# A change to a kernel

A Trainium2 kernel in raw Bass. Each change is traced through the code before it is run; then its result is given, and at the end why.

## The inputs

The reference program's inputs, by name, type and shape:

~~~text
x: float32 [16, 256, 256]
ctx_1024: float32 [16, 77, 256]
L0_xattn_Wq: float32 [256, 256]
L0_xattn_bq: float32 [256]
L0_xattn_Wk: float32 [256, 256]
L0_xattn_bk: float32 [256]
L0_xattn_Wv: float32 [256, 256]
L0_xattn_bv: float32 [256]
L0_xattn_Wo: float32 [256, 256]
L0_xattn_bo: float32 [256]
L0_ffn_gate_w: float32 [8, 256]
L0_ffn_lb_bias: float32 [8]
L0_ffn_w1: float32 [8, 256, 256]
L0_ffn_w2: float32 [8, 256, 256]
L0_ffn_cfc: float32 [256, 256]
L0_ffn_cproj: float32 [256, 256]
~~~

## The kernel

This version passes the check below. Parts that the changes do not touch are left out, as marked.

~~~python
from contextlib import ExitStack
import concourse.bass as bass
import numpy as np
from concourse import mybir
F32 = mybir.dt.float32
BF16 = mybir.dt.bfloat16
I32 = mybir.dt.int32
U32 = mybir.dt.uint32
ALU = mybir.AluOpType
ACT = mybir.ActivationFunctionType
AX = mybir.AxisListType
P = 128
NK = 77
NH = 16
DH = 16
D = 256
KC = D // P
T = 2
TOK = T * P
E = 8
SW = 80
ROUNDS = 4
SPARE = 18
BANK = 512
SB = 3
ORDER = (8, 0, 1, 2, 3, 4, 5, 6, 7)
EXPERTS = E + 1
LN_EPS = 1e-5
class Signal:
    def __init__(self, sem, per):
        self.sem, self.per = sem, per
    def at(self, b, k=None):
        k = self.per if k is None else max(k, 0)
        value = (b + 1) * self.per + k
        return max(value, 0) if isinstance(value, int) else value
def xattn_moe_kernel(nc, x, ctx_in, wq, wk, wv, wo, bq, bk, bv, bo, gate_w, lb_bias, w1, w2, cfc, cproj,
                     ident_in, head_of_in, iota_in, keep_in, inv_k_in, out):
    NB = x.shape[0]
    sw_dram = nc.dram_tensor("sw_scratch", [E, TOK], F32, kind="Internal").ap()
    with ExitStack() as stack:
        def sb(name, shape, dt=F32):
            return stack.enter_context(nc.sbuf_tensor(name, shape, dt))
        def ps(name, shape):
            return stack.enter_context(nc.psum_tensor(name, shape, F32))
        signals = []
        def sig(name, per=1):
            signals.append(Signal(stack.enter_context(nc.semaphore(name)), per))
            return signals[-1]
        def plain(name):
            return stack.enter_context(nc.semaphore(name))
        wq_sb, wk_sb, wv_sb, wo_sb = (sb(n, [P, KC, D]) for n in ("wq_sb", "wk_sb", "wv_sb", "wo_sb"))
        w1_sb = sb("w1_sb", [P, E + 1, KC, D])
        w2_sb = sb("w2_sb", [P, E + 1, KC, D])
        gate_sb = sb("gate_sb", [P, KC, E])
        bq_sb, bk_sb = sb("bq_sb", [P, KC]), sb("bk_sb", [P, KC])
        bv_sb = sb("bv_sb", [NK, D])
        bo_sb = sb("bo_sb", [P, D])
        lb_sb = sb("lb_sb", [P, E])
        ident = sb("ident", [P, P])
        head_of = sb("head_of", [P, 8])
        iota = sb("iota", [P, E])
        keep = sb("keep", [P, NH * 8])
        inv_k = sb("inv_k", [P, NH * 8])
        ones = sb("ones", [P, 1])
        half_pow, neg_half_pow = sb("half_pow", [P, T * E]), sb("neg_half_pow", [P, T])
        x_sb = sb("x_sb", [P, 2, T, D])
        ctx_sb = sb("ctx_sb", [NK, D])
        ctxT = sb("ctxT", [P, KC, NK])
        kT = sb("kT", [P, KC, NK])
        k_diag = sb("k_diag", [P, KC, 8, NK])
        v_pad = sb("v_pad", [NK, 2, NH, 2 * DH])
        ln_stats, ln_mv, ln_rstd = sb("ln_stats", [P, T, 6]), sb("ln_mv", [P, T, 2]), sb("ln_rstd", [P, T])
        ln_veps, ln_minus, ln_shift = (sb(f"ln_{n}", [P, T]) for n in ("veps", "minus", "shift"))
        xn = sb("xn", [P, T, D])
        xnT = sb("xnT", [P, KC, TOK])
        qT = sb("qT", [P, KC, TOK])
        S = sb("S", [P, 2, T, NH, NK])
        top8 = sb("top8", [P, T, NH, 8])
        csum = sb("csum", [P, T, NH * 8])
        bounds = sb("bounds", [P, T, NH * 8])
        tau = sb("tau", [P, 2, T, NH])
        over = sb("over", [P, 2, T, NH, NK])
        attn = sb("attn", [P, T, NH, NK])
        signs = sb("signs", [P, 2, T, NH, SW], BF16)
        fold_a, fold_b = sb("fold_a", [P, T, NH, SW // 2], BF16), sb("fold_b", [P, T * NH, SW // 4], BF16)
        fsum, den = sb("fsum", [P, T * NH]), sb("den", [P, T * NH])
        rden, step = sb("rden", [P, T * NH]), sb("step", [P, T * NH])
        spare_f, spare_n, spare_r = (sb(f"spare_{n}", [P, T * NH]) for n in "fnr")
        tol, asum, unsettled = (sb(n, [P, T * NH]) for n in ("tol", "asum", "unsettled"))
        unsettled_any = sb("unsettled_any", [P, 1])
        unsettled_count = sb("unsettled_count", [1, 1], I32)
        attnT = sb("attnT", [NK, T, NH, P])
        OT = sb("OT", [P, KC, TOK])
        xb = sb("xb", [P, 2, T, D])
        x1 = sb("x1", [P, 2, T, D])
        f_stats, f_mv, f_rstd = sb("f_stats", [P, T, 6]), sb("f_mv", [P, T, 2]), sb("f_rstd", [P, T])
        f_veps, f_minus, f_shift = (sb(f"f_{n}", [P, T]) for n in ("veps", "minus", "shift"))
        x1n = sb("x1n", [P, T, D])
        x1nT = sb("x1nT", [P, 2, KC, TOK])
        biased, best = sb("biased", [P, T, E]), sb("best", [P, T, 8])
        best_at, best_f = sb("best_at", [P, T, 8], U32), sb("best_f", [P, T, 2])
        first, chosen = sb("first", [P, T, E]), sb("chosen", [P, T, E])
        sigm, wsel = sb("sigm", [P, T, E]), sb("wsel", [P, T, E])
        wsum, wrec, wnorm = sb("wsum", [P, T]), sb("wrec", [P, T]), sb("wnorm", [P, T, E])
        sw = sb("sw", [P, T, E])
        swT = sb("swT", [E, TOK])
        sw_all = sb("sw_all", [P, 2, E, TOK])
        g = sb("g", [P, 2, KC, TOK])
        hid = sb("hid", [P, 2, KC, TOK])
        y = sb("y", [P, T, D])
        s_ps = ps("s_ps", [P, SB, BANK])
        h_ps = ps("h_ps", [P, 2, KC, TOK])
        y_ps = ps("y_ps", [P, T, D])
        m_ps = ps("m_ps", [P, 2, BANK])
        w_att, w_ffn, consts, spare_step = (plain(n) for n in ("w_att_loaded", "w_ffn_loaded", "consts_set",
                                                               "spare_step"))
        x_loaded = [plain(f"x_loaded_{p}") for p in range(2)]
        ctx_loaded = sig("ctx_loaded", 16)
        sw_stored, sw_spread, out_stored = sig("sw_stored", 16), sig("sw_spread", 16), sig("out_stored", 16)
        ctxT_done, ctxT_taken = sig("ctxT_done"), sig("ctxT_taken")
        k_done, k_taken = sig("k_done"), sig("k_taken")
        v_done, v_taken = sig("v_done"), sig("v_taken", 2)
        xT_done, xT_taken = sig("xT_done", T), sig("xT_taken", T)
        q_done, q_taken = sig("q_done", KC), sig("q_taken", KC)
        o_done, o_taken = sig("o_done", T), sig("o_taken", T)
        count_done, count_taken = sig("count_done"), sig("count_taken")
        wo_done, x1_done = sig("wo_done", T), sig("x1_done", T)
        x1T_done, x1T_taken = sig("x1T_done", T), sig("x1T_taken", T)
        logits_done, logits_sigm = sig("logits_done"), sig("logits_sigm")
        swT_done, swT_taken = sig("swT_done"), sig("swT_taken")
        k_diag_ready = sig("k_diag_ready")
        s_done, s_taken = sig("s_done", T), sig("s_taken", T)
        veps_ready, rstd_ready, shift_ready = sig("veps_ready", T), sig("rstd_ready"), sig("shift_ready")
        xn_ready = sig("xn_ready", T)
        ln_chain = sig("ln_chain", 2 * T)
        top_chain = sig("top_chain", 3 * T)
        tau_first, tau_ready = sig("tau_first", T), sig("tau_ready", ROUNDS)
        over_ready, relu_done, sign_done = (sig(n, ROUNDS * T) for n in ("over_ready", "relu_done", "sign_done"))
        f_summed, signs_folded = sig("f_summed", ROUNDS * T), sig("signs_folded", ROUNDS * T)
        attn_over, attn_ready, attn_summed = (sig(n, T) for n in ("attn_over", "attn_ready", "attn_summed"))
        newton_chain = sig("newton_chain", 4 * ROUNDS)
        check_chain, unsettled_known, attn_checked = sig("check_chain", 4), sig("unsettled_known"), sig("attn_checked")
        aT_done, aT_taken = sig("aT_done", 4 * T), sig("aT_taken", 4 * T)
        xb_ready = sig("xb_ready")
        f_chain, f_veps_ready = sig("f_chain", 2 * T), sig("f_veps_ready", T)
        f_rstd_ready, f_shift_ready, x1n_ready = sig("f_rstd_ready"), sig("f_shift_ready"), sig("x1n_ready", T)
        gate_chain, w_ready, sw_ready = sig("gate_chain", 10), sig("w_ready"), sig("sw_ready")
        l1_done, gated, hid_ready, l2_done = (sig(n, EXPERTS) for n in ("l1_done", "gated", "hid_ready", "l2_done"))
        y_ready = sig("y_ready", T)
        def x_loads(b):
            return 8 * b + 16
        def rt(r, t):
            return r * T + t + 1
        def row(ap, n):
            return ap.rearrange("(a n) -> a n", a=1).broadcast_to([n, ap.shape[0]])
        def chunked(w):
            return w.rearrange("(k p) n -> p k n", p=P)
        waits_stood = {e: plain(f"waits_stood_{n}") for n, e in
                       (("dve", mybir.EngineType.DVE), ("sp", mybir.EngineType.SP))}
        def stand(eng):
            eng.sem_inc(waits_stood[eng.engine], 1)
        block = stack.enter_context(nc.Block())
        N_ATT_LOADS = 4 + 10
        N_CONSTS = 6
        def turns(eng, turn, first=None):
            if first is not None:
                first()
            turn(0, 0, 1, new=True)
            turn(1, 1, 0, new=True, mid=True)
            turn(2, 0, 1, new=True, mid=True, late=True)
            with eng.Fori(3, NB - 1, 2) as b:
                turn(b, 1, 0, new=True, mid=True, late=True, old=True)
                turn(b + 1, 0, 1, new=True, mid=True, late=True, old=True)
            turn(NB - 1, 1, 0, new=True, mid=True, late=True, old=True, ahead=False)
            turn(NB, 0, 1, mid=True, late=True, old=True)
            turn(NB + 1, 1, 0, late=True, old=True)
            turn(NB + 2, 0, 1, old=True)
        @block.sync
        def _(sp):
            def load_context(b):
                sp.wait_ge(ctxT_done.sem, ctxT_done.at(b - 1))
                stand(sp)
                sp.dma_start(ctx_sb[:], ctx_in[b]).then_inc(ctx_loaded.sem, 16)
            def load_x(b, p):
                sp.wait_ge(xn_ready.sem, xn_ready.at(b - 2))
                stand(sp)
                sp.wait_ge(xb_ready.sem, xb_ready.at(b - 2))
                stand(sp)
                sp.dma_start(x_sb[:, p], x[b].rearrange("(t p) d -> p t d", p=P)).then_inc(x_loaded[p], 16)
            def spread_weights(f, p):
                sp.wait_ge(swT_taken.sem, swT_taken.at(f))
                stand(sp)
                sp.dma_start(sw_dram[:], swT[:]).then_inc(sw_stored.sem, 16)
                sp.wait_ge(sw_stored.sem, sw_stored.at(f))
                stand(sp)
                sp.wait_ge(gated.sem, gated.at(f - 2))
                stand(sp)
                sp.dma_start(sw_all[:, p],
                             sw_dram.rearrange("(a e) n -> a (e n)", a=1).broadcast_to([P, E * TOK])
                             ).then_inc(sw_spread.sem, 16)
            def store(f):
                sp.wait_ge(y_ready.sem, y_ready.at(f))
                stand(sp)
                sp.dma_start(out[f].rearrange("(t p) d -> p t d", p=P), y[:]).then_inc(out_stored.sem, 16)
            def turn(b, p, q, new=False, late=False, old=False):
                if new:
                    load_context(b + 1)
                    load_x(b + 2, p)
                if late:
                    spread_weights(b - 2, p)
                if old:
                    store(b - 3)
            sp.dma_start(ctx_sb[:], ctx_in[0]).then_inc(ctx_loaded.sem, 16)
            sp.dma_start(x_sb[:, 0], x[0].rearrange("(t p) d -> p t d", p=P)).then_inc(x_loaded[0], 16)
            for dst, src in ((wk_sb, wk), (wv_sb, wv), (wq_sb, wq), (wo_sb, wo)):
                sp.dma_start(dst[:], chunked(src)).then_inc(w_att, 16)
            sp.dma_start(x_sb[:, 1], x[1].rearrange("(t p) d -> p t d", p=P)).then_inc(x_loaded[1], 16)
            turn(0, 0, 1, new=True)
            turn(1, 1, 0, new=True)
            turn(2, 0, 1, new=True, late=True)
            with sp.Fori(3, NB - 3, 2) as b:
                turn(b, 1, 0, new=True, late=True, old=True)
                turn(b + 1, 0, 1, new=True, late=True, old=True)
            turn(NB - 3, 1, 0, new=True, late=True, old=True)
            load_context(NB - 1)
            for b in range(NB - 2, NB + 3):
                turn(b, b % 2, 1 - b % 2, late=b < NB + 2, old=True)
            sp.wait_ge(out_stored.sem, out_stored.at(NB - 1))
        @block.gpsimd
        def _(pool):
            for s in signals:
                pool.sem_inc(s.sem, s.per)
            pool.sem_inc(x_loaded[1], 8)
            for t, v in ((ones, 1.0), (half_pow, 0.5), (neg_half_pow, -0.5)):
                pool.memset(t[:], v).then_inc(consts, 1)
            pool.wait_ge(w_att, 16 * N_ATT_LOADS)
            pool.dma_start(w1_sb[:, 0:E], w1.rearrange("e (k p) n -> p e k n", p=P)).then_inc(w_ffn, 16)
            pool.dma_start(w1_sb[:, E], chunked(cfc)).then_inc(w_ffn, 16)
            pool.dma_start(w2_sb[:, 0:E], w2.rearrange("e (k p) n -> p e k n", p=P)).then_inc(w_ffn, 16)
            pool.dma_start(w2_sb[:, E], chunked(cproj)).then_inc(w_ffn, 16)
            pool.dma_start(gate_sb[:], chunked(gate_w)).then_inc(w_ffn, 16)
            pool.wait_ge(consts, N_CONSTS)
            def new_rstd(b):
                pool.wait_ge(veps_ready.sem, veps_ready.at(b))
                pool.wait_ge(xn_ready.sem, xn_ready.at(b - 1))
                pool.tensor_tensor(ln_rstd[:], ln_veps[:], neg_half_pow[:], ALU.pow).then_inc(rstd_ready.sem, 1)
                pool.wait_ge(rstd_ready.sem, rstd_ready.at(b))
                pool.tensor_tensor(ln_shift[:], ln_minus[:], ln_rstd[:], ALU.mult).then_inc(shift_ready.sem, 1)
            def new_keys(b):
                pool.wait_ge(k_taken.sem, k_taken.at(b))
                pool.wait_ge(s_done.sem, s_done.at(b - 1))
                pool.tensor_tensor(k_diag[:],
                                   kT[:].rearrange("p c (o k) -> p c o k", o=1).broadcast_to([P, KC, 8, NK]),
                                   head_of[:].rearrange("p (c h o) -> p c h o", c=1, o=1).broadcast_to([P, KC, 8, NK]),
                                   ALU.mult).then_inc(k_diag_ready.sem, 1)
            def new_residual(b, p):
                pool.wait_ge(x_loaded[p], x_loads(b))
                pool.wait_ge(x1_done.sem, x1_done.at(b - 2))
                pool.tensor_tensor(xb[:, p], x_sb[:, p],
                                   bo_sb[:].rearrange("p (o d) -> p o d", o=1).broadcast_to([P, T, D]),
                                   ALU.add).then_inc(xb_ready.sem, 1)
            def minus_tau(dst, p, t):
                return pool.tensor_tensor(dst, S[:, p, t],
                                          tau[:, p, t].rearrange("p (h o) -> p h o", o=1).broadcast_to([P, NH, NK]),
                                          ALU.subtract)
            def subtract(b, p, r, t):
                if r:
                    pool.wait_ge(tau_ready.sem, tau_ready.at(b, r))
                else:
                    pool.wait_ge(tau_first.sem, tau_first.at(b, t + 1))
                    pool.wait_ge(tau_ready.sem, tau_ready.at(b - 2))
                minus_tau(over[:, p, t], p, t).then_inc(over_ready.sem, 1)
            def mid_subtract(m, p, t):
                pool.wait_ge(tau_ready.sem, tau_ready.at(m))
                pool.wait_ge(aT_done.sem, aT_done.at(m - 1))
                minus_tau(attn[:, t], p, t).then_inc(attn_over.sem, 1)
            def late_rstd(m):
                pool.wait_ge(f_veps_ready.sem, f_veps_ready.at(m))
                pool.wait_ge(x1n_ready.sem, x1n_ready.at(m - 1))
                pool.tensor_tensor(f_rstd[:], f_veps[:], neg_half_pow[:], ALU.pow).then_inc(f_rstd_ready.sem, 1)
                pool.wait_ge(f_rstd_ready.sem, f_rstd_ready.at(m))
                pool.tensor_tensor(f_shift[:], f_minus[:], f_rstd[:], ALU.mult).then_inc(f_shift_ready.sem, 1)
            def late_weight_roots(m):
                pool.wait_ge(w_ready.sem, w_ready.at(m))
                pool.wait_ge(swT_done.sem, swT_done.at(m - 1))
                pool.tensor_tensor(sw[:].rearrange("p t e -> p (t e)"), wnorm[:].rearrange("p t e -> p (t e)"),
                                   half_pow[:], ALU.pow).then_inc(sw_ready.sem, 1)
            def turn(b, p, q, new=False, mid=False, late=False, old=False, ahead=True):
                if new:
                    new_keys(b)
                if mid:
                    for t in range(T):
                        subtract(b - 1, q, 2, t)
                if new and ahead:
                    new_rstd(b + 1)
                if mid:
                    for t in range(T):
                        subtract(b - 1, q, 3, t)
                if new:
                    for t in range(T):
                        subtract(b, p, 0, t)
                if mid:
                    for t in range(T):
                        mid_subtract(b - 1, q, t)
                if late:
                    late_rstd(b - 2)
                if new:
                    new_residual(b, p)
                    for t in range(T):
                        subtract(b, p, 1, t)
                if late:
                    late_weight_roots(b - 2)
            turns(pool, turn, lambda: new_rstd(0))
        @block.scalar
        def _(act):
            for dst, src in ((ident, ident_in), (head_of, head_of_in), (iota, iota_in), (keep, keep_in),
                             (inv_k, inv_k_in), (bq_sb, bq), (bk_sb, bk)):
                act.dma_start(dst[:], src).then_inc(w_att, 16)
            act.dma_start(bv_sb[:], row(bv, NK)).then_inc(w_att, 16)
            act.dma_start(bo_sb[:], row(bo, P)).then_inc(w_att, 16)
            act.dma_start(lb_sb[:], row(lb_bias, P)).then_inc(w_att, 16)
            act.wait_ge(w_att, 16 * N_ATT_LOADS)
            act.activation(sigm[:, 0, :], iota[:], ACT.Sigmoid)
            def pair(bank):
                return m_ps[:, bank, 0:2 * P].rearrange("p (k n) -> p k n", k=2)
            def new_norm(b, p):
                act.wait_ge(shift_ready.sem, shift_ready.at(b))
                act.wait_ge(xT_done.sem, xT_done.at(b - 1))
                for t in range(T):
                    act.activation(xn[:, t], x_sb[:, p, t], ACT.Identity, bias=ln_shift[:, t:t + 1],
                                   scale=ln_rstd[:, t:t + 1]).then_inc(xn_ready.sem, 1)
            def late_norm(m, p):
                act.wait_ge(f_shift_ready.sem, f_shift_ready.at(m))
                act.wait_ge(x1T_done.sem, x1T_done.at(m - 1))
                for t in range(T):
                    act.activation(x1n[:, t], x1[:, p, t], ACT.Identity, bias=f_shift[:, t:t + 1],
                                   scale=f_rstd[:, t:t + 1]).then_inc(x1n_ready.sem, 1)
            def new_context(b):
                act.wait_ge(ctxT_done.sem, ctxT_done.at(b))
                act.wait_ge(v_done.sem, v_done.at(b - 1))
                act.activation(ctxT[:], m_ps[:, 0, 0:KC * NK].rearrange("p (k n) -> p k n", k=KC),
                               ACT.Copy).then_inc(ctxT_taken.sem, 1)
            def new_keys(b):
                act.wait_ge(k_done.sem, k_done.at(b))
                act.wait_ge(k_diag_ready.sem, k_diag_ready.at(b - 1))
                for c in range(KC):
                    last = act.activation(kT[:, c], m_ps[:, 1, c * NK:(c + 1) * NK], ACT.Identity,
                                          bias=bk_sb[:, c:c + 1])
                last.then_inc(k_taken.sem, 1)
            def new_turned(b, t):
                act.wait_ge(q_done.sem, q_done.at(b - 1))
                act.wait_ge(xT_done.sem, xT_done.at(b, t + 1))
                act.activation(xnT[:, :, t * P:(t + 1) * P], pair(t), ACT.Copy).then_inc(xT_taken.sem, 1)
            def new_queries(b):
                act.wait_ge(s_done.sem, s_done.at(b - 1))
                for c in range(KC):
                    act.wait_ge(q_done.sem, q_done.at(b, c + 1))
                    act.activation(qT[:, c], m_ps[:, c, 0:TOK], ACT.Identity, bias=bq_sb[:, c:c + 1]
                                   ).then_inc(q_taken.sem, 1)
            def new_scores(b, p, t):
                act.wait_ge(s_done.sem, s_done.at(b, t + 1))
                act.wait_ge(attn_checked.sem, attn_checked.at(b - 2))
                flat = S[:, p, t].rearrange("p h k -> p (h k)")
                act.activation(flat[:, 0:12 * NK].rearrange("p (a n) -> p a n", a=2), s_ps[:, 0:2, 0:6 * NK],
                               ACT.Copy, scale=DH ** -0.5)
                act.activation(flat[:, 12 * NK:], s_ps[:, 2, 0:4 * NK], ACT.Copy, scale=DH ** -0.5
                               ).then_inc(s_taken.sem, 1)
            def sign_relu(b, p, r, t):
                act.wait_ge(over_ready.sem, over_ready.at(b, rt(r, t)))
                if r:
                    act.wait_ge(signs_folded.sem, signs_folded.at(b, rt(r - 1, t)))
                else:
                    act.wait_ge(signs_folded.sem, signs_folded.at(b - 2))
                act.activation(signs[:, p, t, :, 0:NK], over[:, p, t], ACT.Sign).then_inc(sign_done.sem, 1)
                act.wait_ge(sign_done.sem, sign_done.at(b, rt(r, t)))
                act.activation(over[:, p, t], over[:, p, t], ACT.Relu).then_inc(relu_done.sem, 1)
            def mid_attention(m, t):
                act.wait_ge(attn_over.sem, attn_over.at(m, t + 1))
                act.activation(attn[:, t], attn[:, t], ACT.Relu).then_inc(attn_ready.sem, 1)
            def late_product(m, t):
                for i in range(4):
                    n = 4 * t + i
                    act.wait_ge(aT_done.sem, aT_done.at(m, n + 1))
                    act.wait_ge(o_done.sem, o_done.at(m - 1, t + 1))
                    act.activation(attnT[:, t, 4 * i:4 * i + 4, :],
                                   s_ps[0:NK, n % SB, :].rearrange("p (h n) -> p h n", h=4),
                                   ACT.Copy).then_inc(aT_taken.sem, 1)
                act.wait_ge(o_done.sem, o_done.at(m, t + 1))
                act.wait_ge(wo_done.sem, wo_done.at(m - 1))
                act.activation(OT[:, :, t * P:(t + 1) * P], pair(t), ACT.Copy).then_inc(o_taken.sem, 1)
            def late_turned(m, p):
                act.wait_ge(l1_done.sem, l1_done.at(m - 2))
                for t in range(T):
                    act.wait_ge(x1T_done.sem, x1T_done.at(m, t + 1))
                    act.activation(x1nT[:, p, :, t * P:(t + 1) * P], pair(t), ACT.Copy).then_inc(x1T_taken.sem, 1)
            def late_sigmoids(m):
                act.wait_ge(logits_done.sem, logits_done.at(m))
                act.wait_ge(w_ready.sem, w_ready.at(m - 1))
                act.activation(sigm[:].rearrange("p t e -> p (t e)"), m_ps[:, 0, 0:T * E],
                               ACT.Sigmoid).then_inc(logits_sigm.sem, 1)
            def late_roots(f):
                act.wait_ge(swT_done.sem, swT_done.at(f))
                act.wait_ge(sw_stored.sem, sw_stored.at(f - 1))
                act.activation(swT[:], m_ps[0:E, 1, 0:TOK], ACT.Copy).then_inc(swT_taken.sem, 1)
            def old_shared(f):
                act.wait_ge(l1_done.sem, l1_done.at(f, 1))
                act.activation(g[:, 0], h_ps[:, 0], ACT.Relu).then_inc(gated.sem, 1)
            def old_square(f, i):
                act.wait_ge(gated.sem, gated.at(f, i + 1))
                act.wait_ge(l2_done.sem, l2_done.at(f, i - 1))
                act.activation(hid[:, i % 2], g[:, i % 2], ACT.Square).then_inc(hid_ready.sem, 1)
            def turn(b, p, q, new=False, mid=False, late=False, old=False, ahead=True):
                def square(i):
                    if old and i == 0:
                        old_shared(b - 3)
                    if old:
                        old_square(b - 3, i)
# ... lines 418 to 456 left out
                if mid:
                    mid_attention(b - 1, 1)
                square(7)
                if new and ahead:
                    new_norm(b + 1, q)
                if new:
                    sign_relu(b, p, 1, 0)
                square(8)
                if new:
                    sign_relu(b, p, 1, 1)
                if late:
                    late_roots(b - 2)
            turns(act, turn, lambda: new_norm(0, 0))
        @block.tensor
        def _(pe):
            pe.wait_ge(w_att, 16 * N_ATT_LOADS)
            pe.wait_ge(consts, N_CONSTS)
            def late_roots(f, new):
                pe.wait_ge(sw_ready.sem, sw_ready.at(f))
                pe.wait_ge(x1T_taken.sem, x1T_taken.at(f))
                if new:
                    pe.wait_ge(v_taken.sem, v_taken.at(f + 2))
                for t in range(T):
                    last = pe.transpose(m_ps[0:E, 1, t * P:(t + 1) * P], sw[:, t, :], ident[:])
                last.then_inc(swT_done.sem, 1)
            def new_context(b):
                pe.wait_ge(ctx_loaded.sem, ctx_loaded.at(b))
                pe.wait_ge(gate_chain.sem, gate_chain.at(b - 3, 1))
                for k in range(KC):
                    last = pe.transpose(m_ps[:, 0, k * NK:(k + 1) * NK], ctx_sb[:, k * P:(k + 1) * P],
                                        ident[0:NK, 0:NK])
                last.then_inc(ctxT_done.sem, 1)
            def new_keys(b):
                pe.wait_ge(ctxT_taken.sem, ctxT_taken.at(b))
                pe.wait_ge(v_taken.sem, v_taken.at(b - 1))
                pe.wait_ge(swT_taken.sem, swT_taken.at(b - 3))
                for c in range(KC):
                    for k in range(KC):
                        last = pe.matmul(m_ps[:, 1, c * NK:(c + 1) * NK], wk_sb[:, k, c * P:(c + 1) * P],
                                         ctxT[:, k, :], start=(k == 0), stop=(k == KC - 1))
                last.then_inc(k_done.sem, 1)
            def new_values(b, late):
                pe.wait_ge(q_taken.sem, q_taken.at(b))
                if late:
                    pe.wait_ge(x1T_taken.sem, x1T_taken.at(b - 2))
                for k in range(KC):
                    last = pe.matmul(m_ps[0:NK, 1, 0:D], ctxT[:, k, :], wv_sb[:, k, :],
                                     start=(k == 0), stop=(k == KC - 1))
                last.then_inc(v_done.sem, 1)
            def new_turned(b, t):
                pe.wait_ge(xn_ready.sem, xn_ready.at(b, t + 1))
                if t:
                    pe.wait_ge(k_taken.sem, k_taken.at(b))
                for k in range(KC):
                    last = pe.transpose(m_ps[:, t, k * P:(k + 1) * P], xn[:, t, k * P:(k + 1) * P], ident[:])
                last.then_inc(xT_done.sem, 1)
            def new_queries(b):
                pe.wait_ge(xT_taken.sem, xT_taken.at(b))
                for c in range(KC):
                    for k in range(KC):
                        last = pe.matmul(m_ps[:, c, 0:TOK], wq_sb[:, k, c * P:(c + 1) * P], xnT[:, k, :],
                                         start=(k == 0), stop=(k == KC - 1))
                    last.then_inc(q_done.sem, 1)
            def new_scores(b, t):
                pe.wait_ge(q_taken.sem, q_taken.at(b))
                pe.wait_ge(k_diag_ready.sem, k_diag_ready.at(b))
                if t:
                    pe.wait_ge(s_taken.sem, s_taken.at(b, t))
                else:
                    pe.wait_ge(aT_taken.sem, aT_taken.at(b - 3))
                for c, h0, n, bank, col in ((0, 0, 6, 0, 0), (0, 6, 2, 1, 0), (1, 0, 4, 1, 2), (1, 4, 4, 2, 0)):
                    last = pe.matmul(s_ps[:, bank, col * NK:(col + n) * NK], qT[:, c, t * P:(t + 1) * P],
                                     k_diag[:, c, h0:h0 + n, :].rearrange("p h k -> p (h k)"),
                                     start=True, stop=True)
                last.then_inc(s_done.sem, 1)
            def late_unsettled(m):
                pe.wait_ge(unsettled_known.sem, unsettled_known.at(m))
                pe.wait_ge(y_ready.sem, y_ready.at(m - 2))
                pe.matmul(y_ps[0:1, 0, 0:1], unsettled_any[:], ones[:], start=True, stop=True
                          ).then_inc(count_done.sem, 1)
            def late_product(m, p, t, new):
                pe.wait_ge(attn_checked.sem, attn_checked.at(m))
                if new:
                    pe.wait_ge(s_taken.sem, s_taken.at(m + 2))
                else:
                    pe.wait_ge(gate_chain.sem, gate_chain.at(m - 1, 1))
                for i in range(4):
                    n = 4 * t + i
                    pe.wait_ge(aT_taken.sem, aT_taken.at(m, n - SB + 1))
                    for j in range(4):
                        last = pe.transpose(s_ps[0:NK, n % SB, j * P:(j + 1) * P], attn[:, t, 4 * i + j, :], ident[:])
                    last.then_inc(aT_done.sem, 1)
                for i in range(4):
                    pe.wait_ge(aT_taken.sem, aT_taken.at(m, 4 * t + i + 1))
                    for j in (0, 2, 1, 3):
                        h = 4 * i + j
                        c, quad = h // 8, h % 8 // 2
                        last = pe.matmul(m_ps[32 * quad:32 * quad + 32, t, c * P:(c + 1) * P], v_pad[:, p, h, :],
                                         attnT[:, t, h, :], start=(h % 2 == 0), stop=(h % 2 == 1))
                last.then_inc(o_done.sem, 1)
            def late_output(m):
                for t in range(T):
                    pe.wait_ge(o_taken.sem, o_taken.at(m, t + 1))
                    for c in range(KC):
                        last = pe.matmul(m_ps[:, t, 0:D], OT[:, c, t * P:(t + 1) * P], wo_sb[:, c, :],
                                         start=(c == 0), stop=(c == KC - 1))
                    last.then_inc(wo_done.sem, 1)
            def late_turned(m):
                for t in range(T):
                    pe.wait_ge(x1n_ready.sem, x1n_ready.at(m, t + 1))
                    for k in range(KC):
                        last = pe.transpose(m_ps[:, t, k * P:(k + 1) * P], x1n[:, t, k * P:(k + 1) * P], ident[:])
                    last.then_inc(x1T_done.sem, 1)
            def late_route(m, p):
                pe.wait_ge(w_ffn, 16 * 5)
                pe.wait_ge(x1T_taken.sem, x1T_taken.at(m))
                for t in range(T):
                    for k in range(KC):
                        last = pe.matmul(m_ps[:, 0, t * E:(t + 1) * E], x1nT[:, p, k, t * P:(t + 1) * P],
                                         gate_sb[:, k, :], start=(k == 0), stop=(k == KC - 1))
                last.then_inc(logits_done.sem, 1)
            def layer1(f, p, i):
                e = ORDER[i]
                if i == 0:
                    pe.wait_ge(w_ffn, 16 * 5)
                pe.wait_ge(gated.sem, gated.at(f, i - 1))
                for c in range(KC):
                    for k in range(KC):
                        last = pe.matmul(h_ps[:, i % 2, c, :], w1_sb[:, e, k, c * P:(c + 1) * P], x1nT[:, p, k, :],
                                         start=(k == 0), stop=(k == KC - 1))
                last.then_inc(l1_done.sem, 1)
            def layer2(f, i, late):
                e = ORDER[i]
                pe.wait_ge(hid_ready.sem, hid_ready.at(f, i + 1))
                if i == 0:
                    pe.wait_ge(y_ready.sem, y_ready.at(f - 1))
                    if late:
                        pe.wait_ge(count_taken.sem, count_taken.at(f + 1))
                for t in range(T):
                    for c in range(KC):
                        last = pe.matmul(y_ps[:, t, :], hid[:, i % 2, c, t * P:(t + 1) * P], w2_sb[:, e, c, :],
                                         start=(i == 0 and t == 0 and c == 0),
                                         stop=(i == EXPERTS - 1 and c == KC - 1), skip_group_check=True)
                last.then_inc(l2_done.sem, 1)
            def turn(b, p, q, new=False, mid=False, late=False, old=False, ahead=True):
                def l1(i):
                    if old:
                        layer1(b - 3, q, i)
                def l2(i):
                    if old:
                        layer2(b - 3, i, late)
                if new:
                    new_context(b)
                l1(0)
                if late:
                    late_unsettled(b - 2)
                if new:
                    new_keys(b)
                    new_turned(b, 0)
                l1(1)
                if new:
                    new_turned(b, 1)
                l2(0)
                if new:
                    new_queries(b)
                l1(2)
                if new:
                    new_scores(b, 0)
                l2(1)
# ... lines 626 to 656 left out
        def _(dve):
            for t, v in ((v_pad, 0.0), (signs[:, :, :, :, NK:SW - 1], 26.0), (signs[:, :, :, :, SW - 1:], 25.0)):
                dve.memset(t[:], v).then_inc(consts, 1)
            dve.wait_ge(w_att, 16 * N_ATT_LOADS)
            dve.wait_ge(consts, N_CONSTS)
            def norm_stats(b, t, src, stats, mv, minus, veps, chain, ready):
                dve.bn_stats(stats[:, t], src).then_inc(chain.sem, 1)
                dve.wait_ge(chain.sem, chain.at(b, 2 * t + 1))
                stand(dve)
                dve.bn_aggr(mv[:, t], stats[:, t]).then_inc(chain.sem, 1)
                dve.wait_ge(chain.sem, chain.at(b, 2 * t + 2))
                dve.tensor_scalar(minus[:, t:t + 1], mv[:, t, 0:1], -1.0, None, ALU.mult)
                dve.tensor_scalar(veps[:, t:t + 1], mv[:, t, 1:2], LN_EPS, None, ALU.add).then_inc(ready.sem, 1)
            def new_stats(b, p):
                dve.wait_ge(x_loaded[p], x_loads(b))
                dve.wait_ge(shift_ready.sem, shift_ready.at(b - 1))
                for t in range(T):
                    norm_stats(b, t, x_sb[:, p, t], ln_stats, ln_mv, ln_minus, ln_veps, ln_chain, veps_ready)
            def new_values(b, p):
                dve.wait_ge(v_done.sem, v_done.at(b))
                dve.wait_ge(o_done.sem, o_done.at(b - 2))
                src = m_ps[0:NK, 1, 0:D].rearrange("p (a j d) -> p a j d", j=2, d=DH)
                bias = bv_sb[:].rearrange("p (a j d) -> p a j d", j=2, d=DH)
                for j in range(2):
                    dst = v_pad[:, p].rearrange("p (a j) d -> p a j d", j=2)[:, :, j, j * DH:(j + 1) * DH]
                    dve.tensor_tensor(dst, src[:, :, j, :], bias[:, :, j, :], ALU.add).then_inc(v_taken.sem, 1)
            def new_tau(b, p, t):
                dve.wait_ge(s_taken.sem, s_taken.at(b, t + 1))
                stand(dve)
                for h in range(NH):
# ... lines 687 to 721 left out
            def flat(ap):
                return ap.rearrange("p t h -> p (t h)")
            def mid_tolerance(m, p):
                tau_m = flat(tau[:, p])
                dve.wait_ge(tau_ready.sem, tau_ready.at(m))
                dve.scalar_tensor_tensor(tol[:], tau_m, -1.0, tau_m, ALU.mult, ALU.max).then_inc(check_chain.sem, 1)
                dve.wait_ge(check_chain.sem, check_chain.at(m, 1))
                dve.tensor_scalar(tol[:], tol[:], 1.0, 5e-7, ALU.max, ALU.mult).then_inc(check_chain.sem, 1)
                dve.wait_ge(check_chain.sem, check_chain.at(m, 2))
                dve.tensor_tensor(tol[:], tol[:], den[:], ALU.mult).then_inc(check_chain.sem, 1)
            def mid_check(m):
                for t in range(T):
                    dve.wait_ge(attn_ready.sem, attn_ready.at(m, t + 1))
                    dve.tensor_reduce(asum[:, t * NH:(t + 1) * NH], attn[:, t], AX.X, ALU.add
                                      ).then_inc(attn_summed.sem, 1)
                dve.wait_ge(check_chain.sem, check_chain.at(m, 3))
                dve.wait_ge(attn_summed.sem, attn_summed.at(m))
                dve.scalar_tensor_tensor(unsettled[:], asum[:], -1.0, tol[:], ALU.add, ALU.is_gt
                                         ).then_inc(check_chain.sem, 1)
                dve.wait_ge(check_chain.sem, check_chain.at(m, 4))
                dve.tensor_reduce(unsettled_any[:], unsettled[:], AX.X, ALU.add).then_inc(unsettled_known.sem, 1)
            def late_verdict(m):
                dve.wait_ge(count_done.sem, count_done.at(m))
                dve.tensor_copy(unsettled_count[:], y_ps[0:1, 0, 0:1]).then_inc(count_taken.sem, 1)
            def late_settle(m, p):
                dve.wait_ge(count_taken.sem, count_taken.at(m))
                stand(dve)
                count = dve.value_load(unsettled_count[0:1, 0:1], min_val=0, max_val=P * T * NH)
                with dve.If(count > 0):
                    spare_steps(p)
                dve.engine_nop().then_inc(attn_checked.sem, 1)
            def spare_steps(p):
                all_s, all_r = (a.rearrange("p t h k -> p (t h) k") for a in (S[:, p], attn[:]))
                tau_m = flat(tau[:, p])
                tau_row = tau_m.rearrange("p (h o) -> p h o", o=1).broadcast_to([P, T * NH, NK])
                K = 9
                with dve.Fori(0, SPARE) as s:
# ... lines 759 to 783 left out
            def late_stats(m, p):
                dve.wait_ge(f_shift_ready.sem, f_shift_ready.at(m - 1))
                dve.wait_ge(xb_ready.sem, xb_ready.at(m))
                for t in range(T):
                    dve.wait_ge(wo_done.sem, wo_done.at(m, t + 1))
                    dve.tensor_tensor(x1[:, p, t], m_ps[:, t, 0:D], xb[:, p, t], ALU.add).then_inc(x1_done.sem, 1)
                for t in range(T):
                    dve.wait_ge(x1_done.sem, x1_done.at(m, t + 1))
                    norm_stats(m, t, x1[:, p, t], f_stats, f_mv, f_minus, f_veps, f_chain, f_veps_ready)
            def late_gate(m):
                dve.wait_ge(logits_sigm.sem, logits_sigm.at(m))
                dve.tensor_tensor(biased[:], m_ps[:, 0, 0:T * E].rearrange("p (t e) -> p t e", t=T),
                                  lb_sb[:].rearrange("p (o e) -> p o e", o=1).broadcast_to([P, T, E]),
                                  ALU.add).then_inc(gate_chain.sem, 1)
                dve.wait_ge(gate_chain.sem, gate_chain.at(m, 1))
# ... lines 799 to 828 left out
                dve.tensor_tensor(wnorm[:], wsel[:],
                                  wrec[:].rearrange("p (t o) -> p t o", o=1).broadcast_to([P, T, E]),
                                  ALU.mult).then_inc(w_ready.sem, 1)
            def old_gates(f, p, i):
                e = ORDER[i]
                if i == 1:
                    dve.wait_ge(sw_spread.sem, sw_spread.at(f))
                    dve.wait_ge(gated.sem, gated.at(f, 1))
                dve.wait_ge(l1_done.sem, l1_done.at(f, i + 1))
                dve.wait_ge(hid_ready.sem, hid_ready.at(f, i - 1))
                dve.scalar_tensor_tensor(g[:, i % 2], h_ps[:, i % 2], 0.0,
                                         sw_all[:, p, e:e + 1, :].broadcast_to([P, KC, TOK]),
                                         ALU.max, ALU.mult).then_inc(gated.sem, 1)
            def old_finish(f, p):
                dve.wait_ge(l2_done.sem, l2_done.at(f))
                dve.wait_ge(out_stored.sem, out_stored.at(f - 1))
                for t in range(T):
                    dve.tensor_tensor(y[:, t], y_ps[:, t, :], x1[:, p, t], ALU.add).then_inc(y_ready.sem, 1)
            def turn(b, p, q, new=False, mid=False, late=False, old=False, ahead=True):
                def gates(i):
                    if old:
                        old_gates(b - 3, q, i)
                def newton_and_gates(stage, b, p, r, i):
                    if stage:
                        newton(b, p, r, lambda: gates(i))
                    else:
                        gates(i)
                def verdict():
                    if late:
                        late_verdict(b - 2)
                if mid:
                    newton(b - 1, q, 1, verdict)
                else:
                    verdict()
                gates(1)
                if new and ahead:
                    new_stats(b + 1, q)
                if late:
                    late_settle(b - 2, p)
                newton_and_gates(mid, b - 1, q, 2, 2)
                if new:
                    new_tau(b, p, 0)
                gates(3)
                if new:
                    new_tau(b, p, 1)
                newton_and_gates(mid, b - 1, q, 3, 4)
                if mid:
                    mid_tolerance(b - 1, q)
                if late:
                    late_stats(b - 2, p)
                gates(5)
                newton_and_gates(new, b, p, 0, 6)
                gates(7)
                if late:
                    late_gate(b - 2)
                if new:
                    new_values(b, p)
                gates(8)
                if mid:
                    mid_check(b - 1)
                if old:
                    old_finish(b - 3, q)
            turns(dve, turn, lambda: new_stats(0, 0))
def kernel(**inputs):
    import concourse.bacc as bacc
    from concourse.bass_utils import run_bass_kernel_spmd
    a = {k.replace("L0_xattn_", "").replace("L0_ffn_", ""): np.ascontiguousarray(v) for k, v in inputs.items()}
    def turned(w):
        return np.ascontiguousarray(np.swapaxes(w, -1, -2))
    arrays = {
        "x": a["x"], "ctx": a["ctx_1024"], "wq": a["Wq"], "wk": a["Wk"], "wv": a["Wv"], "wo": a["Wo"],
        "bq": turned(a["bq"].reshape(KC, P)), "bk": turned(a["bk"].reshape(KC, P)), "bv": a["bv"], "bo": a["bo"],
        "gate_w": turned(a["gate_w"]), "lb_bias": a["lb_bias"], "w1": turned(a["w1"]), "w2": turned(a["w2"]),
        "cfc": turned(a["cfc"]), "cproj": turned(a["cproj"]),
        "ident": np.eye(P, dtype=np.float32),
        "head_of": np.repeat(np.eye(8, dtype=np.float32), DH, axis=0),
        "iota": np.tile(np.arange(E, dtype=np.float32), (P, 1)),
        "keep": np.tile(np.array([0] + [1] * 7, np.float32), (P, NH)),
        "inv_k": np.tile((1.0 / np.arange(1, 9)).astype(np.float32), (P, NH)),
    }
    nc = bacc.Bacc("TRN2", target_bir_lowering=False, num_devices=1)
    args = [nc.dram_tensor(f"in_{n}", v.shape, mybir.dt.from_np(v.dtype), kind="ExternalInput").ap()
            for n, v in arrays.items()]
    out = nc.dram_tensor("out_y", a["x"].shape, F32, kind="ExternalOutput").ap()
    xattn_moe_kernel(nc, *args, out)
    r = run_bass_kernel_spmd(nc, [{f"in_{n}": v for n, v in arrays.items()}], core_ids=[0])
    return r.results[0]["out_y"]
~~~

## The check

Each version is built for the chip and then run in the instruction-level simulator with its race detector on. The run must end, and the outputs must be finite and agree with the reference within bounds. A version can fail by a data race, a semaphore race, a deadlock, NaN or inf, wrong values, a read of memory that it has not written, or a refusal by the build. The simulator fills memory that was never written with NaN and refuses most reads of bytes that still belong to an earlier tile.

## Change 1, to the kernel above

~~~diff
--- before.py
+++ after.py
@@ -23,6 +23,9 @@
 SPARE = 18
 BANK = 512
 SB = 3
+HALF = P // 2
+GH = HALF // DH
+PLACES = (0, 1, 2, 3, 14, 15, 4, 5, 6, 7, 12, 13, 8, 9, 10, 11)
 ORDER = (8, 0, 1, 2, 3, 4, 5, 6, 7)
 EXPERTS = E + 1
 LN_EPS = 1e-5
@@ -57,7 +60,7 @@
         bo_sb = sb("bo_sb", [P, D])
         lb_sb = sb("lb_sb", [P, E])
         ident = sb("ident", [P, P])
-        head_of = sb("head_of", [P, 8])
+        head_of = sb("head_of", [P, GH])
         iota = sb("iota", [P, E])
         keep = sb("keep", [P, NH * 8])
         inv_k = sb("inv_k", [P, NH * 8])
@@ -67,7 +70,7 @@
         ctx_sb = sb("ctx_sb", [NK, D])
         ctxT = sb("ctxT", [P, KC, NK])
         kT = sb("kT", [P, KC, NK])
-        k_diag = sb("k_diag", [P, KC, 8, NK])
+        k_diag = sb("k_diag", [P, KC, GH, NK])
         v_pad = sb("v_pad", [NK, 2, NH, 2 * DH])
         ln_stats, ln_mv, ln_rstd = sb("ln_stats", [P, T, 6]), sb("ln_mv", [P, T, 2]), sb("ln_rstd", [P, T])
         ln_veps, ln_minus, ln_shift = (sb(f"ln_{n}", [P, T]) for n in ("veps", "minus", "shift"))
@@ -250,8 +253,8 @@
                 pool.wait_ge(k_taken.sem, k_taken.at(b))
                 pool.wait_ge(s_done.sem, s_done.at(b - 1))
                 pool.tensor_tensor(k_diag[:],
-                                   kT[:].rearrange("p c (o k) -> p c o k", o=1).broadcast_to([P, KC, 8, NK]),
-                                   head_of[:].rearrange("p (c h o) -> p c h o", c=1, o=1).broadcast_to([P, KC, 8, NK]),
+                                   kT[:].rearrange("p c (o k) -> p c o k", o=1).broadcast_to([P, KC, GH, NK]),
+                                   head_of[:].rearrange("p (c h o) -> p c h o", c=1, o=1).broadcast_to([P, KC, GH, NK]),
                                    ALU.mult).then_inc(k_diag_ready.sem, 1)
             def new_residual(b, p):
                 pool.wait_ge(x_loaded[p], x_loads(b))
@@ -524,9 +527,11 @@
                     pe.wait_ge(s_taken.sem, s_taken.at(b, t))
                 else:
                     pe.wait_ge(aT_taken.sem, aT_taken.at(b - 3))
-                for c, h0, n, bank, col in ((0, 0, 6, 0, 0), (0, 6, 2, 1, 0), (1, 0, 4, 1, 2), (1, 4, 4, 2, 0)):
-                    last = pe.matmul(s_ps[:, bank, col * NK:(col + n) * NK], qT[:, c, t * P:(t + 1) * P],
-                                     k_diag[:, c, h0:h0 + n, :].rearrange("p h k -> p (h k)"),
+                for c, r, h0, n, bank, col in ((0, 0, 0, 4, 0, 0), (0, 1, 0, 4, 1, 0), (1, 0, 0, 4, 2, 0),
+                                               (1, 1, 2, 2, 0, 4), (1, 1, 0, 2, 1, 4)):
+                    rows = slice(r * HALF, (r + 1) * HALF)
+                    last = pe.matmul(s_ps[:, bank, col * NK:(col + n) * NK], qT[rows, c, t * P:(t + 1) * P],
+                                     k_diag[rows, c, h0:h0 + n, :].rearrange("p h k -> p (h k)"),
                                      start=True, stop=True)
                 last.then_inc(s_done.sem, 1)
             def late_unsettled(m):
@@ -549,10 +554,11 @@
                 for i in range(4):
                     pe.wait_ge(aT_taken.sem, aT_taken.at(m, 4 * t + i + 1))
                     for j in (0, 2, 1, 3):
-                        h = 4 * i + j
+                        place = 4 * i + j
+                        h = PLACES[place]
                         c, quad = h // 8, h % 8 // 2
                         last = pe.matmul(m_ps[32 * quad:32 * quad + 32, t, c * P:(c + 1) * P], v_pad[:, p, h, :],
-                                         attnT[:, t, h, :], start=(h % 2 == 0), stop=(h % 2 == 1))
+                                         attnT[:, t, place, :], start=(h % 2 == 0), stop=(h % 2 == 1))
                 last.then_inc(o_done.sem, 1)
             def late_output(m):
                 for t in range(T):
@@ -901,7 +907,7 @@
         "gate_w": turned(a["gate_w"]), "lb_bias": a["lb_bias"], "w1": turned(a["w1"]), "w2": turned(a["w2"]),
         "cfc": turned(a["cfc"]), "cproj": turned(a["cproj"]),
         "ident": np.eye(P, dtype=np.float32),
-        "head_of": np.repeat(np.eye(8, dtype=np.float32), DH, axis=0),
+        "head_of": np.tile(np.repeat(np.eye(GH, dtype=np.float32), DH, axis=0), (2, 1)),
         "iota": np.tile(np.arange(E, dtype=np.float32), (P, 1)),
         "keep": np.tile(np.array([0] + [1] * 7, np.float32), (P, NH)),
         "inv_k": np.tile((1.0 / np.arange(1, 9)).astype(np.float32), (P, NH)),
~~~

### Trace

1. Hunks in the diff's order.
   - Constants: `HALF = 64`, `GH = 64 // 16 = 4`, and the table `PLACES` of 16 entries.
   - `head_of` shrinks from [128, 8] to [128, 4].
   - `k_diag` shrinks from [128, 2, 8, 77] to [128, 2, 4, 77].
   - Pool `new_keys`: both broadcasts go to [P, KC, GH, NK]; semaphores are unchanged.
   - PE `new_scores`: four matmuls of 128 rows become five of 64 rows, into `s_ps` banks 0, 1, 2.
   - PE `late_product`: `attnT` is indexed by place, while `v_pad`, `c` and `quad` are indexed by `PLACES[place]`.
   - Host `head_of`: eye(4) repeated 16 times and tiled twice.

2. Shapes of the mask. `np.repeat(np.eye(4), 16, axis=0)` is [64, 4], and the tile with (2, 1) gives [128, 4]. That matches `sb("head_of", [P, GH])` in the DMA from `head_of_in`. The view `"p (c h o) -> p c h o"` with c=1, o=1 gives h=4, which broadcasts to [128, 2, 4, 77]. Row r carries a one at column (r % 64) // 16. Memory only shrinks.

3. Is `k_diag` still right for each head? Row r of chunk c belongs to head 8c + r // 16. For rows 0–63, local h selects head 8c + h; for rows 64–127 it selects head 8c + 4 + h. A matmul over only 64 rows sums just the wanted group. Contracting all 128 rows would mix two heads, but each new matmul slices `rows` on both operands, so the mixing does not arise.

4. Columns written in `s_ps`, by hand:
   - (0,0,0,4,0,0): heads 0–3, bank 0, columns 0–307.
   - (0,1,0,4,1,0): heads 4–7, bank 1, columns 0–307.
   - (1,0,0,4,2,0): heads 8–11, bank 2, columns 0–307.
   - (1,1,2,2,0,4): heads 14, 15, bank 0, columns 308–461.
   - (1,1,0,2,1,4): heads 12, 13, bank 1, columns 308–461.

   ScalarE reads `s_ps[:, 0:2, 0:6 * NK]`, which is 462 columns in each of two banks, then `s_ps[:, 2, 0:4 * NK]`, which is 308. Every column read is written, and 462 is below 512.

5. Does the place order equal `PLACES`? Bank 0 gives 0,1,2,3,14,15; bank 1 gives 4,5,6,7,12,13; bank 2 gives 8,9,10,11. The table is the same sequence. S, tau, attn and `attnT` all carry places, and the printed steps between (subtract, Relu, Sign, reductions) treat the 16 positions alike. The host tables `keep` and `inv_k` repeat the same eight values for each. Bodies of `new_tau`, `newton` and `spare_steps` are partly left out; nothing printed there names a head.

6. Legality of the operands. `qT[64:128, ...]` and `k_diag[64:128, ...]` both start at partition 64 with 64 rows, and the outputs start at partition 0. The Trainium skill's tensor page lets a matmul's row tile follow the SBUF start partition at 0/32/64/96, and the two operands agree. `qT` is written whole by ACT before `q_taken`; `k_diag` is written whole by Pool before `k_diag_ready`. PE waits on both.

7. PSUM flags in the scores. Every matmul has `start=True, stop=True`. Does the fourth, in bank 0, spoil the first? It clears only the written bits of the bank, and the first is already a finished single-matmul group. Data stays, so nothing is lost.

8. Different row tiles in one bank. Bank 0 receives matmul 1 from rows 0–63 and matmul 4 from rows 64–127, with no semaphore between them. Bank 1 receives matmuls 2 and 5, both from rows 64–127. Bank 2 has one writer. Can 1 and 4 overlap? The Trainium skill's PSUM page warns that two row tiles writing one bank × quadrant at once collide. Matmul 3 stands between them and uses the same rows 0–63 as matmul 1 with other stationary data. Matmuls start in program order, so matmul 4 cannot start before matmul 3, and matmul 3 needs the row strips that matmul 1 is streaming through. That argues against an overlap in streaming; the drain tail is not fully settled by it. The pair is on one queue and touches disjoint bytes. This stays the main residual risk.

9. Across t and across turns. For t=1, `pe.wait_ge(s_taken.sem, s_taken.at(b, t))` makes PE wait for ACT to finish both reads of t=0, hence after `s_done`, before bank 0 is written by rows 0–63 again. For t=0 the wait is `aT_taken.at(b - 3)`, and the same PE program has `late_product` for m = b - 2 later behind `s_taken.at(m + 2)`. No wait was removed. The single `s_done` increment on matmul 5 covers all five, because matmuls complete in program order even across row tiles.

10. `late_product` accumulation. Groups are head pairs 2k, 2k+1, and `first_mm` clears a whole bank × quadrant. Heads in issue order:
    - i=0: 0,2,1,3, quadrants 0,1,0,1, c=0.
    - i=1: 14,4,15,5, quadrants 3,2,3,2.
    - i=2: 6,12,7,13, quadrants 3,2,3,2.
    - i=3: 8,10,9,11, quadrants 0,1,0,1, c=1.

    Could two groups be open in one quadrant? In i=1, head 14 opens quadrant 3 and head 15 closes it, while 4 and 5 use quadrant 2. In i=2, 6/7 open quadrant 3 after 15, and 12/13 open quadrant 2 after 5. With 12, 13 beside 4, 5 the clear would have lost a partial sum; the choice of 14, 15 for places 4 and 5 avoids it.

11. Output columns. Over 16 places each head appears once, so all eight (c, quadrant) cells of `m_ps[:, t, 0:256]` get an even head with start and an odd head with stop; even precedes odd in every pair. `attnT[:, t, place, :]` lies in 4i..4i+3, covered by `aT_taken.at(m, 4 * t + i + 1)`. `v_pad[:, p, h, :]` is by head, as `new_values` writes it.

12. Weighing. Layout, masks, table, flags and waits agree. The riskiest new access is matmul 4 into bank 0 from the other row tile (step 8), held off by matmul 3's use of rows 0–63 in between. If anything fails, a reported bank conflict comes first. The forecast is a pass.

Verdict before the run: it passes the check (chance of passing: 76 in 100).

### Result

The version failed with a data race.

~~~text
PsumBankConflict: PSUM bank conflict (core 0): PE WRITE(s_ps) and the earlier PE WRITE(s_ps) both use PSUM bank 0, partitions 0-31, and nothing orders them: the earlier instruction is PE instruction #15 and engine PE is only synchronized with PE instructions through #14. PSUM collision: two Tensor Engine matmuls from different row tiles (stationary operands at SBUF partitions 0 and 64, tiling mode 64x128) write the same PSUM bank quadrant (partitions 0-127 and 0-127) without ordering. The PE array runs different row tiles of one tiling mode concurrently; on trn2 this is NRT error 1004 (PSUM_COLLISION) at 4 or more fp32 columns per matmul and silently wrong sums at 1-2 columns.
Prior Instruction I-1796 :  PE Matmult wait:S[aT_taken]>=0 out=[dt.float32@s_ps_set:[[1536, 128], [1, 308]]] in=[dt.float32@k_diag_set:[[616, 64], [1, 308]], dt.float32@qT_set:[[512, 64], [1, 128]]] start_tensor_calc=True stop_tensor_calc=True tile_size=(64, 128) tile_position=(0, 0) 
Current Instruction I-1799 :  PE Matmult out=[dt.float32@s_ps_set+308:[[1536, 128], [1, 154]]] in=[dt.float32@k_diag_set+39886:[[616, 64], [1, 154]], dt.float32@qT_set+33024:[[512, 64], [1, 128]]] start_tensor_calc=True stop_tensor_calc=True tile_size=(64, 128) tile_position=(64, 0) 
~~~

## Trying a fix

Step 8 named this pair: I-1796 is its matmul 1 (PE instruction #15, stationary partition 0), I-1799 its matmul 4 (partition 64), both in bank 0. Program order is not completion order, so matmul 4 needs matmul 1's semaphore; eight full PSUM banks leave no separate bank.

~~~diff
--- before.py
+++ after.py
@@ -134,4 +134,5 @@
         k_diag_ready = sig("k_diag_ready")
         s_done, s_taken = sig("s_done", T), sig("s_taken", T)
+        s_first = sig("s_first", T)
         veps_ready, rstd_ready, shift_ready = sig("veps_ready", T), sig("rstd_ready"), sig("shift_ready")
         xn_ready = sig("xn_ready", T)
@@ -531,7 +532,11 @@
                                                (1, 1, 2, 2, 0, 4), (1, 1, 0, 2, 1, 4)):
                     rows = slice(r * HALF, (r + 1) * HALF)
+                    if bank == 0 and r == 1:
+                        pe.wait_ge(s_first.sem, s_first.at(b, t + 1))
                     last = pe.matmul(s_ps[:, bank, col * NK:(col + n) * NK], qT[rows, c, t * P:(t + 1) * P],
                                      k_diag[rows, c, h0:h0 + n, :].rearrange("p h k -> p (h k)"),
                                      start=True, stop=True)
+                    if bank == 0 and r == 0:
+                        last.then_inc(s_first.sem, 1)
                 last.then_inc(s_done.sem, 1)
             def late_unsettled(m):
~~~

Matmul 1 raises `s_first` on completion and matmul 4 waits for that count, T per turn on top of the start value the `signals` loop adds. Bank 1 is written only from rows 64–127 and bank 2 only from rows 0–63; the return to rows 0–63 in bank 0 is ordered by `s_taken` or `k_diag_ready`. One more semaphore and a wait of PE on itself are the new risks, both small; a fault in left-out lines could still show. Chance of passing: 90 in 100.

The patched version passed the check.

The run confirms that one completion wait closes the reported race and that nothing further fails in the check; it was not run on a chip. The patch cures the fault and keeps the split into row tiles.

"Program order is not completion order" is false: matmuls complete in program order, but those of different row tiles may write at the same time. "Bank 1 is written only" holds within `new_scores`; `late_product`'s transposes write every `s_ps` bank.

## Why change 1 failed

The deciding rule is on the Trainium skill's PSUM page: different row tiles may not access one bank at the same time, and software must synchronize them. Before the change each score matmul contracted all 128 rows, so every writer was one row tile and queue order was enough.

On a chip this is a real hazard: the page measured error 1004 at four or more fp32 columns. Whether these two overlap in time, with the third matmul between, is not run.

The trace in hindsight. Step 8 went wrong, and step 12 rested on it. The step found the exact pair and the rule, then argued that "matmul 4 cannot start before matmul 3, and matmul 3 needs the row strips that matmul 1 is streaming through". That is issue and start order, with the drain admitted open, taken as protection. The rule asks for synchronization. "The pair is on one queue and touches disjoint bytes" is no defence: the collision goes by bank × quadrant. Step 7's "already a finished single-matmul group" holds for the flags only: no wait showed that matmul 1 had completed when matmul 4 began.

Step 9's claim that one `s_done` covers all five is about completion order, which the skill states; it does not keep two writes apart in time. Its check of t=1 stands: `s_taken.at(b, t)` orders that next use of the bank.

Step 10's "would have lost a partial sum" is right: with `for j in (0, 2, 1, 3)`, 12 and 13 beside 4 and 5 would put two open groups in quadrant 2, and the second start would clear the first group's bits.

To carry over. When a matmul is split into row tiles by SBUF start partition, list for each PSUM bank × quadrant the row tiles that write it; any two different ones of one tiling mode need a wait on completion or an explicit drain between them, whatever the queue order or columns.
